# A change to a kernel

A Trainium2 kernel in raw Bass. Each change is traced through the code before it is run; then its result is given, and at the end why.

## The inputs

From the reference program:

~~~python
kernel_name = 'mk_adaln_attn_ffn_d2_seqx_r8_00ec2e'
~~~

The reference program's inputs, by name, type and shape:

~~~text
x: float32 [4, 256, 256]
fside_BxSxS_0: float32 [4, 256, 256]
cond_512: float32 [4, 64]
L0_cond_w: float32 [256]
L0_cond_u: float32 [256]
L0_attn_Wq: float32 [256, 256]
L0_attn_bq: float32 [256]
L0_attn_Wk: float32 [256, 256]
L0_attn_bk: float32 [256]
L0_attn_Wv: float32 [256, 256]
L0_attn_bv: float32 [256]
L0_attn_Wo: float32 [256, 256]
L0_attn_bo: float32 [256]
L0_cond2_w: float32 [256]
L0_cond2_u: float32 [256]
L0_ffn_W1: float32 [1024, 256]
L0_ffn_b1: float32 [1024]
L0_ffn_W2: float32 [256, 1024]
L0_ffn_b2: float32 [256]
L1_cond_w: float32 [256]
L1_cond_u: float32 [256]
L1_attn_Wq: float32 [256, 256]
L1_attn_Wk: float32 [256, 256]
L1_attn_Wv: float32 [256, 256]
L1_attn_Wb: float32 [256, 16]
L1_attn_bb: float32 [16]
L1_attn_Wo: float32 [256, 256]
L1_cond2_w: float32 [256]
L1_cond2_u: float32 [256]
L1_ffn_wg: float32 [256, 8]
L1_ffn_fc1_w: float32 [8, 256, 1024]
L1_ffn_fc1_b: float32 [8, 1024]
L1_ffn_fc2_w: float32 [8, 1024, 256]
L1_ffn_fc2_b: float32 [8, 256]
~~~

## The kernel

This version passes the check below. Parts that the changes do not touch are left out, as marked.

~~~python
from contextlib import ExitStack
import numpy as np
import concourse.bass as bass
from concourse import mybir
F32 = mybir.dt.float32
F32R = mybir.dt.float32r
BF16 = mybir.dt.bfloat16
I32 = mybir.dt.int32
ALU = mybir.AluOpType
ACT = mybir.ActivationFunctionType
AX = mybir.AxisListType
P = 128
B, T, D = 4, 256, 256
N = B * T
CT = D // P
H = 16
HD = D // H
HALF = HD // 2
QT = T // P
VW = HD + 1
NW = 2
NV = 3
GH = 4
NG = H // GH
GHS = (4, 2)
NGS = tuple(H // g for g in GHS)
HID = 1024
MT = HID // P
# ... lines 29 to 32 left out
BLK = 32
NB = P // BLK
NS = T // BLK
HQ = 4
# ... lines 37 to 42 stand in the diff
SROWS = sum(hi - lo for lo, hi in RUNS_Q) * HD
MROWS = SROWS + 2
# ... lines 45 to 52 left out
PRODUCTS = ((0, 0), (0, 1), (1, 0))
RINGS = {
# ... lines 55 to 61 stand in the diff
    ("wo", 0): ("big", ("dve",)), ("wo", 1): ("mid", ("dve",)),
    ("fc1", None): ("big", ("act",)), ("fc2", None): ("big", ("act",)),
# ... lines 64 to 69 left out
BANKS = {"big": ((0, 1, 2), (3, 4, 5)), "mid": ((0, 1), (2, 3)), "small": ((6,), (7,))}
def ring_of(step):
# ... lines 72 to 80 stand in the diff
        o += [unit] + ahead[i * len(ahead) // len(chain):(i + 1) * len(ahead) // len(chain)]
# ... lines 82 to 88 stand in the diff
         ("proj", 0, 1), ("split", 0, 1), ("wkv", 1, 0), ("scale", 1, 0), ("weigh", 0, 2), ("values", 3)]
    o += groups("scores", 0, 0) + [("minus", 0, 0), ("max", 0, 0), ("weigh", 1, 0)]
# ... lines 91 to 108 left out
    o += [("fc1", 0, m) for m in range(MT)] + [("weigh", 3, 0), ("weigh", 3, 1)]
    o += [("fc1", 1, m) for m in range(MT)] + [("wkv", 3, 2), ("scale", 3, 2), ("wkv", 3, 3), ("scale", 3, 3), ("weigh", 3, 2)]
# ... lines 111 to 157 stand in the diff
    for e in range(E - 2):
        o += [("hsplit", e, 1), ("wsplit", e + 2, 0), ("up", e + 1, 0), ("dispT", e + 2), ("hsplit", e + 1, 0), ("down", e),
# ... lines 160 to 163 left out
    return o
ORDER = make_order()
# ... lines 166 to 172 stand in the diff
            if step[0:2] == ("gate", 2):
                o.append(step)
                continue
            if ring_of(step) and any(ring_of(h) for h in held):
                o += held
                held = []
            held.append(step)
            continue
# ... lines 181 to 187 stand in the diff
DVE_ORDER = lag(ORDER)
def count_rings():
    seen = {r: 0 for r in BANKS}
    freed = {(r, s, e): 0 for r in BANKS for s in range(2) for e in ("act", "dve")}
    last = {}
    out = {}
    for step in ORDER:
# ... lines 195 to 199 left out
        slot = n % 2
        before = {}
# ... lines 202 to 204 left out
        after = {}
# ... lines 206 to 213 left out
NUMBER = {}
for _step in ORDER:
    NUMBER[_step] = sum(1 for s in NUMBER if s[0] == _step[0])
# ... lines 217 to 232 left out
def program(nc, d):
    with ExitStack() as ctx:
        def sem(name):
            return ctx.enter_context(nc.semaphore(name))
# ... lines 237 to 242 left out
        def take(n, at=None):
            if at is None:
                at, top[0] = top[0], top[0] + n
                assert top[0] <= words, (top[0], words)
            return arena[:, at:at + n]
# ... lines 248 to 254 left out
        identb = take(P // 2).bitcast(BF16)
        maskb = take(4 * P // 2).bitcast(BF16).rearrange("p (a b) -> p a b", a=4)
        QK, KQ, QK_STRICT, KQ_STRICT = range(4)
# ... lines 258 to 264 left out
        G = [v3(take(CT * N), CT) for _ in range(2)]
        wq, wk, wo = (v3(take(CT * D), CT) for _ in range(3))
# ... lines 267 to 273 left out
        stack = {}
# ... lines 275 to 285 left out
        vz = [f[:, 0:NS * Q4 * HD].rearrange("p (s q e) -> p s q e", s=NS, q=Q4) for f in vflat]
        prob = take(H * (T + P)).rearrange("p (h t) -> p h t", h=H)
        otok = v3(take(QT * D), QT)
        oT = v3(take(CT * T), CT)
# ... lines 290 to 301 left out
        later = [[take(Q4 * (T - (s + 1) * BLK)).rearrange("p (q i) -> p q i", q=Q4) for s in range(NS - 1)]
                 for _ in range(2)]
        ublk = take(NS * Q4 * BLK).rearrange("p (s q e) -> p s q e", s=NS, q=Q4)
        diag = take(BLK * BLK)
        blkA = take(BLK * BLK)
        blkX = take(BLK * BLK)
        blkT = take(BLK * BLK // 4)
# ... lines 309 to 316 stand in the diff
        def oraw(layer, b):
            return v3(oraw0 if layer == 0 else invT[b % 2], 4)
# ... lines 319 to 343 left out
        def tern_tmp(i):
# ... lines 345 to 355 stand in the diff
                n += B // 2
            return 16 * n * (1 if name == "q" else HQ)
# ... lines 358 to 376 left out
        def pair(slot):
            return psum[:, 2 * slot:2 * slot + 2, :]
# ... lines 379 to 382 left out
        def heads_of(layer, slot):
            if layer:
                return (pair(slot)[:, 0, :].rearrange("p (h t) -> p h t", h=GHS[1]),
# ... lines 386 to 395 stand in the diff
            return psum[:, 6 + slot, :]
# ... lines 397 to 402 left out
        ones_ready = sem("ones_rows_ready")
# ... lines 404 to 412 left out
        gate_ready = sem("gate_ready")
        tanh_ready = sem("tanh_ready")
# ... lines 415 to 421 stand in the diff
        tern_in = sem("ternary_abs")
# ... lines 423 to 431 left out
        blocks_ready = sem("blocks_ready")
        inv_ready = sem("inverses_ready")
        invT_ready = sem("inverses_T_ready")
        z_ready = sem("rhs_ready")
        acc_written = sem("updates_written")
        pad_ready = sem("zero_columns_ready")
# ... lines 438 to 456 left out
        def wait_done(eng, step, by):
            ring, slot, n, before, after = USE[step]
            eng.wait_ge(freed[ring, slot, by], after[by])
        def wait_pe(eng, step):
            eng.wait_ge(written[USE[step][0]], USE[step][2] + 1)
        Z_PER_B = 2 * (NS - 1)
        def z_count(b, s, half):
            return Z_PER_B * b + 2 * (s - 1) + half + 1
        def upd_count(b, s, half):
            return Z_PER_B * b + 2 * s + half + 1
        @block.sync
        def _(sp):
# ... lines 469 to 483 left out
            sp.dma_start(d["disp"][0:E * CAP, :].rearrange("(p a) c -> p a c", p=P),
                         zero.unsqueeze(1).to_broadcast([P, E * CAP // P, D])).then_inc(disp_zero, 16)
            def load_expert(e):
                for i in range(2):
                    if e >= NW:
                        sp.wait_ge(w_second[i], e - NW + 1)
                    sp.dma_start(fcw[e % NW][i], d[("fc1", "fc2")[i]][e]).then_inc(w_loaded[e % NW], 16)
            def load_dispatched(e):
                if e >= 2:
# ... lines 493 to 525 stand in the diff
                    wait_done(sp, step, "act")
                    src = mT[rows_order.index(step) % 2]
                    if kind == "max":
                        sp.dma_start(stack[name, b % 2][SROWS:MROWS, :, :], src[0:2 * QT * H, :]
                                     ).then_inc(mrows[name, b % 2], 16)
# ... lines 531 to 575 left out
        def _(pe):
            def acquire(step):
                ring, slot, n, before, after = USE[step]
                for key in before:
                    pe.wait_ge(freed[key], before[key])
                return slot
            def mm(out, lhsT, rhs, start=True, stop=True):
                return nc.tensor.matmul(out, lhsT, rhs, start=start, stop=stop)
            def wrote(step, ins):
                ins.then_inc(written[USE[step][0]], 1)
            count = {}
            for step in ORDER:
# ... lines 588 to 611 left out
                elif kind == "vproj":
# ... lines 613 to 616 left out
                    for s in range(NS):
                        for ci in range(CT):
                            tok = b * T + s * BLK
                            for hh in range(HQ):
# ... lines 621 to 666 stand in the diff
                        h = j * GHS[layer] + jj
                        mm(hi[:, jj, :], q_[0:SROWS, h, P:T], k_[0:SROWS, h, 0:T], True, False)
# ... lines 669 to 674 left out
                elif kind in ("max", "kmax"):
                    n = rows_order.index(step)
                    pe.wait_ge(mparts_ready[kind], NUMBER[step] + 1)
# ... lines 678 to 680 left out
                elif kind == "probs":
                    _, layer, b, j = step
                    par = b % 2
# ... lines 684 to 692 stand in the diff
                        h = j * GHS[layer] + jj
                        mm(hi[:, jj, :], k_[0:MROWS, h, 0:P], q_[0:MROWS, h, 0:T], True, False)
# ... lines 695 to 700 left out
                elif kind == "pv":
# ... lines 702 to 710 left out
                    for h in range(H):
                        out = two(layer, slot).rearrange("p a (g t) -> p (a g) t", g=2)[(h % 4) * 32:(h % 4) * 32 + 32, h // 4, :]
                        mm(out, val[:, h * VW:h * VW + 32], prob[:, h, 0:T], True, False)
                        at = (H + h) * VW
# ... lines 715 to 756 left out
                elif kind == "fc2":
# ... lines 758 to 764 left out
                    wrote(step, last)
# ... lines 766 to 773 stand in the diff
                            rows = slice(hh * BLK, (hh + 1) * BLK)
                            last = nc.tensor.matmul(acc(half)[rows, qq, (s + 1) * BLK:T], ublk[rows, s, q, :],
                                                    later[b % 2][s][rows, q, :], start=s == 0 and qq == 0, stop=True,
                                                    skip_group_check=True)
                    last.then_inc(acc_written, 1)
                elif kind == "solve":
# ... lines 780 to 786 stand in the diff
                    slot = acquire(step)
                    for qq in range(QP):
                        q = half * QP + qq
# ... lines 790 to 796 stand in the diff
                    pe.wait_ge(gated, NUMBER["gate", 3, B - 1] + 1)
                    slot = acquire(step)
# ... lines 799 to 805 left out
                elif kind in ("ytok", "xtok"):
                    n = step[1]
                    slot = acquire(step)
                    src = G[1] if kind == "ytok" else xT
# ... lines 810 to 862 left out
        def _(act):
            own = [0]
            def step_(ins):
                own[0] += 1
                ins.then_inc(act_own, 1)
            def settle():
                act.wait_ge(act_own, own[0])
            def filled(step):
                wait_pe(act, step)
                return USE[step][1]
            def give_back(step, ins):
                ins.then_inc(freed[USE[step][0], USE[step][1], "act"], 1)
# ... lines 875 to 879 left out
            for step in ORDER:
# ... lines 881 to 920 left out
                elif kind == "proj" and step[1] == 0:
# ... lines 922 to 928 left out
                    for o, bias in ((0, col["bq"]), (1, col["bk"])):
                        for ct in range(CT):
                            cs = slice(ct * T, (ct + 1) * T)
                            src = big(slot, o)[:, cs]
# ... lines 933 to 936 left out
                            else:
                                step_(ins)
# ... lines 939 to 949 stand in the diff
                    n = rows_order.index(step)
                    slot = filled(step)
                    if n >= 2:
                        prev = rows_order[n - 2]
                        nm = "q" if prev[0] == "max" else "kq"
                        act.wait_ge(mrows[nm, prev[2] % 2], row_count(nm, prev[1], prev[2]))
                    out = single(slot)[:, 0:P // 2].bitcast(BF16)
                    give_back(step, A(mT[n % 2][0:2 * QT * H, :], out[0:2 * QT * H, :], ACT.Copy))
                elif kind == "probs":
# ... lines 959 to 964 left out
                    scale = 1.0 if layer else SCORE_SCALE
# ... lines 966 to 1006 stand in the diff
                    slot = filled(step)
                    n = NUMBER[step]
                    if layer == 0:
                        if b:
                            wait_pe(act, ("otr", 0, b - 1))
# ... lines 1012 to 1069 left out
        def _(dve):
            V = nc.vector
            own = [0]
            def st(ins):
                own[0] += 1
                ins.then_inc(dve_own, 1)
            def settle():
                dve.wait_ge(dve_own, own[0])
            def link(ins):
                st(ins)
                settle()
            def filled(step):
                wait_pe(dve, step)
                return USE[step][1]
            def give_back(step, ins):
                ins.then_inc(freed[USE[step][0], USE[step][1], "dve"], 1)
# ... lines 1086 to 1107 left out
            for step in DVE_ORDER:
# ... lines 1109 to 1182 left out
                elif kind == "split":
                    layer, b = step[1:3]
                    n = layer * B + b
                    if layer:
                        of = step[3:4]
# ... lines 1188 to 1190 left out
                    else:
                        of, o = (1, 0), slice(0, 2)
                        wait_done(dve, ("proj", layer, b), "act")
# ... lines 1194 to 1198 left out
                        dve.wait_ge(parts_ready[i], n + 1)
                elif kind == "kscores":
# ... lines 1201 to 1212 stand in the diff
                        wait_pe(dve, ("kmax", 1, b - 1))
                        wait_done(dve, ("kscores", layer, b - 1, KG - 1), "act")
# ... lines 1215 to 1217 left out
                    V.tensor_tensor(nbias.rearrange("p (s q) -> p s q", q=Q4)[:, ss], hi, lo, ALU.add).then_inc(nbias_ready, 1)
                    if g == KG - 1:
                        dve.wait_ge(nbias_ready, NUMBER[step] + 1)
                        V.nop().then_inc(mparts_ready["kmax"], 1)
                elif kind == "scores":
                    _, layer, b, j = step
                    slot = filled(step)
                    mneg = mnegs["max"]
                    n = GHS[layer]
                    hi, lo = heads_of(layer, slot)
                    st(V.tensor_reduce(mneg[:, H + j * n:H + (j + 1) * n], hi, axis=AX.X, op=ALU.max, negate=True))
                    give_back(step, V.tensor_reduce(mneg[:, j * n:(j + 1) * n], lo, axis=AX.X, op=ALU.max, negate=True))
                elif kind == "minus":
                    _, layer, b = step
                    n = NUMBER[step]
                    mneg, mpart = mnegs["max"], mparts["max"]
# ... lines 1234 to 1254 left out
                elif kind == "wo":
# ... lines 1256 to 1259 left out
                    if layer == 0:
                        for ct in range(CT):
                            ins = V.scalar_tensor_tensor(out=y[:, ct, :], in0=src[:, ct, :],
# ... lines 1263 to 1323 left out
                elif kind == "vproj":
# ... lines 1325 to 1329 left out
                    src = pair(slot)[:, :, 0:NB * VB].rearrange("p a (s n) -> p a s n", s=NB)[:, :, :, Q4 * HD:VB]
                    dst = beta[b % 2].rearrange("p (a s q) -> p a s q", a=2, q=Q4)
                    for a in range(2):
                        ins = V.tensor_tensor(dst[:, a], src[:, a], bbb.unsqueeze(1).to_broadcast([P, NB, Q4]), ALU.add)
# ... lines 1334 to 1338 left out
                    after_give_back(step)
# ... lines 1340 to 1355 stand in the diff
                elif kind == "inverse":
                    b = step[1]
                    dve.wait_ge(inv_ready, b + 1)
                    if b >= 2:
                        wait_pe(dve, ("otr", 1, b - 2))
# ... lines 1361 to 1363 left out
                elif kind == "update":
                    _, b, s, half = step
                    qs = slice(half * QP, (half + 1) * QP)
                    dve.wait_ge(acc_written, upd_count(b, s, half))
# ... lines 1368 to 1375 stand in the diff
                            st(ins)
                elif kind == "solve":
                    _, b, s, half = step
                    slot = filled(step)
                    if b and s == 0:
                        dve.wait_ge(u_moved, 16 * HQ * NS * b)
# ... lines 1382 to 1424 left out
                    link(V.tensor_tensor(R["slot"][s], R["base"][s], pos, ALU.add))
                    link(V.tensor_tensor(tmp, R["slot"][s], tr, ALU.subtract))
# ... lines 1427 to 1435 left out
                            link(V.tensor_tensor(R["gate"][i], R["m"][i], R["tmp"][1], ALU.mult))
                            st(V.tensor_tensor(R["gate"][i], R["gate"][i], R["valid"][i], ALU.mult))
                            link(V.tensor_tensor(R["slot"][i], R["slot"][i], R["valid"][i], ALU.mult))
                        first, last, swap, gap = R["key"][0], R["key"][1], R["pos"][0], R["pos"][1]
                        st(V.tensor_tensor(first, R["slot"][0], R["slot"][1], ALU.min))
                        st(V.tensor_tensor(last, R["slot"][0], R["slot"][1], ALU.max))
                        st(V.tensor_tensor(swap, R["slot"][0], R["slot"][1], ALU.is_gt))
                        link(V.tensor_tensor(gap, R["gate"][1], R["gate"][0], ALU.subtract))
# ... lines 1444 to 1446 left out
                        st(V.tensor_tensor(R["gate"][0], R["gate"][0], gap, ALU.add))
                        link(V.tensor_tensor(R["gate"][1], R["gate"][1], gap, ALU.subtract))
# ... lines 1449 to 1486 left out
                elif kind in ("early", "late"):
# ... lines 1488 to 1490 left out
                    ins = V.scalar_tensor_tensor(out=outt[:, t, :], in0=got[i][:, t, :], scalar=R["gate"][i][:, t:t + 1],
# ... lines 1492 to 1497 left out
        def _(pool):
            own = [0]
            def link(ins):
                own[0] += 1
                ins.then_inc(pool_own, 1)
                pool.wait_ge(pool_own, own[0])
# ... lines 1504 to 1510 stand in the diff
            G_.memset(zero, 0.0).then_inc(zeroed, 1)
# ... lines 1512 to 1515 left out
            for step in ORDER:
# ... lines 1517 to 1530 left out
                elif kind == "quant":
# ... lines 1532 to 1538 stand in the diff
                    pool.wait_ge(gate_ready, NUMBER["weigh", 3, B - 1] + 1)
                    G_.memset(ublk, 0.0).then_inc(pad_ready, 1)
# ... lines 1541 to 1544 left out
                elif kind == "route":
                    wait_pe(pool, ("vproj", B - 1))
                    G_.dma_start(wgate, d["wg"]).then_inc(loaded["att1"], 16)
                elif kind == "blocks":
# ... lines 1549 to 1558 left out
                    for k in range(BLK - 1):
                        rows, w = BLK - 1 - k, k + 1
# ... lines 1561 to 1563 left out
                        ins = G_.tensor_tensor(X3[:, k + 1:BLK, 0:w], X3[:, k + 1:BLK, 0:w], tmp, ALU.add)
# ... lines 1565 to 1602 left out
    of = p // H
# ... lines 1604 to 1607 left out
    later = p[None, :] > p[:, None]
# ... lines 1609 to 1621 left out
    ct, dd, hh = np.meshgrid(np.arange(CT), np.arange(HALF), np.arange(H), indexing="ij")
# ... lines 1623 to 1634 left out
    for layer in range(2):
        for name, cols_ in (("q", perm), ("k", perm), ("v", slice(None)), ("o", slice(None))):
# ... lines 1637 to 1642 left out
    d["parts"] = nc.dram_tensor("parts", (2 * B, 2, 3, CT, P, T), BF16, kind="Internal").ap()
# ... lines 1644 to 1649 left out
~~~

## The check

Each version is built for the chip and then run in the instruction-level simulator with its race detector on. The run must end, and the outputs must be finite and agree with the reference within bounds. A version can fail by a data race, a semaphore race, a deadlock, NaN or inf, wrong values, a read of memory that it has not written, or a refusal by the build. The simulator fills memory that was never written with NaN and refuses most reads of bytes that still belong to an earlier tile.

## Change 1, to the kernel above

~~~diff
--- before.py
+++ after.py
@@ -37,6 +37,8 @@
 Q4 = H // HQ
 QP = Q4 // 2
 KG = 5
+KP = 4
+NK = 3
 VB = Q4 * HD + Q4
 RUNS_Q = ((0, 1), (0, 2), (1, 3), (0, 1))
 RUNS_K = ((0, 2), (0, 2), (0, 1), (2, 3))
@@ -55,7 +57,7 @@
     ("proj", 0): ("big", ("act", "dve")), ("proj", 1): ("mid", ("dve",)), ("vproj", None): ("mid", ("act", "dve")),
     ("scores", 0): ("big", ("dve",)), ("scores", 1): ("mid", ("dve",)),
     ("probs", 0): ("big", ("act",)), ("probs", 1): ("mid", ("act",)),
-    ("kscores", None): ("mid", ("act",)), ("kprobs", None): ("mid", ("act",)),
+    ("kscores", None): ("mid", ("act",)), ("kdiag", None): ("mid", ("act",)), ("kprobs", None): ("mid", ("act",)),
     ("pv", 0): ("big", ("act",)), ("pv", 1): ("mid", ("act",)),
     ("otr", 0): ("big", ("dve",)), ("otr", 1): ("mid", ("dve",)),
     ("oT", 0): ("big", ("act",)), ("oT", 1): ("mid", ("act",)),
@@ -72,9 +74,10 @@
     if (step[0], None) in RINGS:
         return RINGS[step[0], None]
     return RINGS.get((step[0], step[1] if len(step) > 1 else None))
-def group_blocks(g, scores):
-    blocks = {0: (7,), 1: (0, 6), 2: (1, 5), 3: (2, 4), 4: (3,)}[g]
-    return blocks if scores else tuple(sorted(NS - 1 - s for s in blocks))
+def group_blocks(g):
+    return {0: (7,), 1: (0, 6), 2: (1, 5), 3: (2, 4), 4: (3,)}[g]
+def later_blocks(g):
+    return {0: (0,), 1: (1, 6), 2: (2, 5), 3: (3, 4)}[g]
 def spread(chain, ahead):
     o = []
     for i, unit in enumerate(chain):
@@ -82,7 +85,7 @@
     return o
 def make_order():
     def groups(kind, layer, b):
-        n = KG if kind in ("kscores", "kprobs") else NGS[layer]
+        n = {"kscores": KG, "kprobs": KP}.get(kind, NGS[layer])
         return [(kind, layer, b, j) for j in range(n)]
     o = [("keys", 0), ("values", 0), ("wkv", 0, 0), ("scale", 0, 0), ("keys", 1), ("weigh", 0, 0), ("gate", 0, 0), ("values", 1), ("wkv", 0, 1), ("scale", 0, 1),
          ("proj", 0, 0), ("split", 0, 0), ("weigh", 0, 1), ("gate", 0, 1), ("keys", 2), ("keys", 3), ("values", 2), ("wkv", 0, 2), ("scale", 0, 2),
@@ -111,47 +114,36 @@
     o += [("fc2", 0, 0), ("fc2", 0, 1), ("weigh", 3, 3), ("fc2", 1, 0), ("fc2", 1, 1), ("quant",)]
     def keys_then_queries(b):
         return [("proj", 1, b, 1), ("split", 1, b, 1), ("proj", 1, b, 0), ("split", 1, b, 0)]
-    o += [("requant", 0), ("gate", 2, 0)] + keys_then_queries(0) + [("vproj", 0), ("requant", 1), ("gate", 2, 1)]
-    o += keys_then_queries(1) + [("vproj", 1), ("requant", 2), ("requant", 3)]
-    o += groups("kscores", 1, 0) + [("kmax", 1, 0)] + groups("scores", 1, 0)[:4] + groups("kprobs", 1, 0)
-    o += [("den", 0), ("blocks", 0)]
-    o += groups("scores", 1, 0)[4:] + [("minus", 1, 0), ("max", 1, 0)] + groups("kscores", 1, 1) + [("kmax", 1, 1), ("gate", 2, 2)]
-    o += groups("probs", 1, 0) + groups("kprobs", 1, 1)
-    behind = [[("proj", 1, 2, 1), ("split", 1, 2, 1)], [("proj", 1, 2, 0), ("split", 1, 2, 0)], [("vproj", 2)]]
+    o += [("requant", 0), ("gate", 2, 0)] + keys_then_queries(0) + [("qload", 0), ("vproj", 0), ("requant", 1), ("gate", 2, 1)]
+    o += keys_then_queries(1) + [("qload", 1), ("vproj", 1), ("requant", 2), ("requant", 3), ("gate", 2, 2)]
+    o += groups("kscores", 1, 0) + [("kmax", 1, 0)] + groups("scores", 1, 0)[:4] + [("kdiag", 0), ("den", 0), ("blocks", 0)]
+    o += groups("kprobs", 1, 0) + groups("scores", 1, 0)[4:] + [("minus", 1, 0), ("max", 1, 0)]
+    o += groups("kscores", 1, 1) + [("kmax", 1, 1)] + keys_then_queries(2)
+    o += groups("probs", 1, 0) + [("qload", 2), ("kdiag", 1)] + groups("kprobs", 1, 1) + [("vproj", 2)]
+    def one_each(steps):
+        return [[step] for step in steps]
+    def queries(b):
+        return one_each(groups("scores", 1, b)) + [[("minus", 1, b), ("max", 1, b)]]
+    def out(b):
+        return [[("oT", 1, b)], [("wo", 1, b), ("gate", 3, b)]]
+    p1, p2, p3 = (one_each(groups("probs", 1, b)) for b in range(1, B))
+    ahead = [queries(1) + one_each(groups("kscores", 1, 2)) + [[("kmax", 1, 2)], [("gate", 2, 3)], [("proj", 1, 3, 1), ("split", 1, 3, 1)],
+                                                             [("proj", 1, 3, 0), ("split", 1, 3, 0)], [("vproj", 3)], [("kdiag", 2)]],
+             [[("otr", 1, 0)]] + p1[:3] + [[("oT", 1, 0)]] + p1[3:6] + out(0)[1:] + p1[6:] + [[("qload", 3)]]
+             + one_each(groups("kscores", 1, 3)) + [[("kmax", 1, 3)]] + queries(2)[:4] + [[("kdiag", 3)]] + queries(2)[4:],
+             [[("otr", 1, 1)]] + p2[:3] + [[("oT", 1, 1)]] + p2[3:6] + out(1)[1:] + p2[6:] + queries(3),
+             [[("otr", 1, 2)]] + p3[:3] + [[("oT", 1, 2)]] + p3[3:6] + out(2)[1:] + p3[6:]]
     for b in range(B):
-        solve = [[("inverse", b), ("solve", b, 0, 0), ("solve", b, 0, 1)]]
+        solve = [[("inverse", b)] + ([("den", b + 1), ("blocks", b + 1)] if b + 1 < B else []) + [("solve", b, 0, 0), ("solve", b, 0, 1)]]
         for s in range(1, NS):
             solve += [[(kind, b, s - (kind == "update"), half) for half in range(2)] for kind in ("update", "solve")]
-        ahead = behind
-        later = [[g] for g in groups("scores", 1, b + 1)] if b + 1 < B else []
-        if later:
-            later[-1] += [("minus", 1, b + 1), ("max", 1, b + 1)]
-        if b + 2 < B:
-            for i, g in enumerate(groups("kscores", 1, b + 2)):
-                later.insert(2 * i + 2, [g])
-            later.append([("kmax", 1, b + 2)])
-        ahead += later
-        if b + 1 < B:
-            ahead[0][0:0] = [("den", b + 1), ("blocks", b + 1)]
-        o += sum(spread(solve, ahead), [])
+        o += sum(spread(solve, ahead[b]), [])
         if b + 2 < B:
             o += groups("kprobs", 1, b + 2)[:3]
         o += [("pv", 1, b)]
         if b + 2 < B:
             o += groups("kprobs", 1, b + 2)[3:]
-        behind = [[("otr", 1, b)]]
-        if b + 3 < B:
-            behind += [[("gate", 2, b + 3), ("proj", 1, b + 3, 1)], [("split", 1, b + 3, 1), ("proj", 1, b + 3, 0)],
-                       [("split", 1, b + 3, 0), ("vproj", b + 3)]]
-        if b + 1 < B:
-            behind += [[g] for g in groups("probs", 1, b + 1)[:4]]
-        behind += [[("oT", 1, b)]]
-        if b + 1 < B:
-            behind += [[g] for g in groups("probs", 1, b + 1)[4:6]]
-        behind += [[("wo", 1, b), ("gate", 3, b)]]
-        if b + 1 < B:
-            behind += [[g] for g in groups("probs", 1, b + 1)[6:]]
-    o += sum(behind, [])
+    o += [("otr", 1, B - 1)] + sum(out(B - 1), [])
     o += [("route",)] + [("ytok", i) for i in range(B)] + [("choice", 0), ("rank", 0), ("choice", 1), ("rank", 1)]
     o += [("xtok", i) for i in range(B)]
     o += [("wsplit", 0, 0), ("wsplit", 0, 1), ("wsplit", 1, 0), ("wsplit", 1, 1), ("dispT", 0), ("up", 0, 0), ("dispT", 1), ("hsplit", 0, 0), ("up", 0, 1)]
@@ -166,7 +158,7 @@
 def lag(order):
     o, held, solving = [], [], False
     for step in order:
-        chain = step[0] in ("inverse", "update", "solve")
+        chain = step[0] in ("inverse", "update", "solve", "den", "blocks")
         if step[0] == "inverse":
             solving = True
         if solving and not chain:
@@ -181,7 +173,7 @@
         o.append(step)
         if step[0] == "solve" and step[2] == NS - 1 or not solving:
             solving = solving and step[-1] == 0
-        if chain and step[-1] == 1 or not solving:
+        if step[0] in ("update", "solve") and step[-1] == 1 or not solving:
             o += held
             held = []
     return o + held
@@ -309,8 +301,10 @@
         invT = [take(BLK * BLK) for _ in range(2)]
         cT = take(BLK)
         beta = [take(NS * Q4) for _ in range(2)]
-        ncc = [take(NS * Q4) for _ in range(3)]
+        ncc = [take(NS * Q4) for _ in range(B)]
         nbias = take(NS * Q4)
+        stack["k", 2] = take(H * T // 2).bitcast(BF16).rearrange("p (h t) -> p h t", h=H)
+        vz.append(take(NS * Q4 * HD).rearrange("p (s q e) -> p s q e", s=NS, q=Q4))
         zz = c_["masks"][:, 0:Q4 * HD].rearrange("p (q e) -> p q e", q=Q4)
         accn = c_["masks"][:, P:P + Q4 * BLK].rearrange("p (q e) -> p q e", q=Q4)
         top[0] = max(top[0], e_end)
@@ -345,11 +339,12 @@
             return v3(tern_flat, (CT, MT)[i])
         def x_count(g, b):
             return (g - 1) * B + b + 1
+        def stack_of(name, layer, b):
+            return b % (NK if layer and name == "k" else 2)
         def stack_count(name, layer, b):
-            n = b // 2 + 1
-            if layer and name != "kq":
-                n += B // 2
-            return 16 * len(RUNS_Q) * n
+            loads = [(l, i) for l in range(layer + 1) for i in range(B) if (l, i) <= (layer, b) and (l or name != "kq")
+                     and stack_of(name, l, i) == stack_of(name, layer, b)]
+            return 16 * len(RUNS_Q) * len(loads)
         def row_count(name, layer, b):
             n = b // 2 + 1
             if layer and name == "q":
@@ -386,10 +381,13 @@
                         pair(slot)[:, 1, 0:GHS[1] * P].rearrange("p (h t) -> p h t", h=GHS[1]))
             return (wide(slot).rearrange("p a (h t) -> p (a h) t", h=2),
                     big(slot, 2).rearrange("p (h t) -> p h t", h=GH))
-        def block_cols(slot, g, s, n):
-            most = T - g * BLK
+        def block_cols(slot, most, n):
             at = 0 if n == most else 2 * most
             return pair(slot)[:, :, at:at + 2 * n].rearrange("p a (q n) -> p a q n", q=QP)
+        def score_cols(slot, g, s):
+            return block_cols(slot, T - g * BLK, (s + 1) * BLK)
+        def later_cols(slot, g, s):
+            return block_cols(slot, T - (g + 1) * BLK, T - (s + 1) * BLK)
         def acc(half):
             return psum[:, 4 + half, :].rearrange("p (q i) -> p q i", q=QP)
         def single(slot):
@@ -415,7 +413,7 @@
         gated = sem("gated")
         x_ready = sem("x_ready")
         parts_ready = [sem(f"{n}_parts_ready") for n in ("q", "k")]
-        stacked = {(o, p): sem(f"stacked_{o}{p}") for o in ("q", "k", "kq") for p in range(2)}
+        stacked = {(o, p): sem(f"stacked_{o}{p}") for o in ("q", "k", "kq") for p in range(NK if o == "k" else 2)}
         parts_stored = [sem(f"{n}_parts_stored") for n in ("q", "k")]
         mparts_ready = {k: sem(f"{k}_parts_ready") for k in ("max", "kmax")}
         mrows = {(o, p): sem(f"max_rows_{o}{p}") for o in ("q", "kq") for p in range(2)}
@@ -493,33 +491,46 @@
                     wait_pe(sp, ("dispT", e - 2))
                 sp.dma_start(dtok[e % 2], d["disp"][e * CAP:(e + 1) * CAP, :].rearrange("(s p) c -> p s c", p=P)
                              ).then_inc(dtok_loaded[e % 2], 16)
+            def load_stack(name, layer, b, i, runs):
+                at = stack_of(name, layer, b)
+                rows = d["parts"][layer * B + b, i].rearrange("a c (e h) t -> (a c e) h t", h=H)
+                r = 0
+                for lo, hi in runs:
+                    sp.dma_start(stack[name, at][r:r + (hi - lo) * HD, :, :], rows[lo * HD:hi * HD, :, :]
+                                 ).then_inc(stacked[name, at], 16)
+                    r += (hi - lo) * HD
             for step in ORDER:
                 kind = step[0]
                 if kind == "split":
                     layer, b = step[1:3]
-                    par = b % 2
                     n = layer * B + b
                     of = step[3:] or (1, 0)
                     for o in of:
                         sp.wait_ge(parts_ready[o], n + 1)
                         sp.dma_start(d["parts"][n, 1 - o].rearrange("a c p t -> p a c t"),
                                      part[:, o].rearrange("p a (c t) -> p a c t", c=CT)).then_inc(parts_stored[o], 16)
-                    for o in of:
-                        sp.wait_ge(parts_stored[o], 16 * (n + 1))
-                        if b >= 2:
-                            wait_pe(sp, ("probs", layer, b - 2, NGS[layer] - 1))
+                    if 1 in of:
+                        sp.wait_ge(parts_stored[1], 16 * (n + 1))
+                        if layer == 0 and b >= 2:
+                            wait_pe(sp, ("probs", 0, b - 2, NGS[0] - 1))
                         elif layer == 1:
-                            wait_pe(sp, ("probs", 0, b + 2, NG - 1))
-                        names = [("k", RUNS_K)] + ([("kq", RUNS_Q)] if layer else []) if o else [("q", RUNS_Q)]
-                        for name, runs in names:
-                            if name == "kq" and b == 1:
+                            wait_pe(sp, ("probs", 0, b + 2, NGS[0] - 1) if b < 2 else ("probs", 1, max(0, b - NK), NGS[1] - 1)
+                                    if b >= NK else ("fc2", 1, CT - 1))
+                        load_stack("k", layer, b, 0, RUNS_K)
+                        if layer:
+                            if b == 1:
                                 sp.wait_ge(x_ready, 2 * B)
-                            rows = d["parts"][n, 1 - o].rearrange("a c (e h) t -> (a c e) h t", h=H)
-                            r = 0
-                            for lo, hi in runs:
-                                sp.dma_start(stack[name, par][r:r + (hi - lo) * HD, :, :], rows[lo * HD:hi * HD, :, :]
-                                             ).then_inc(stacked[name, par], 16)
-                                r += (hi - lo) * HD
+                            elif b >= 2:
+                                wait_pe(sp, ("kprobs", 1, b - 2, KP - 1))
+                            load_stack("kq", layer, b, 0, RUNS_Q)
+                    if layer == 0:
+                        sp.wait_ge(parts_stored[0], 16 * (n + 1))
+                        load_stack("q", layer, b, 1, RUNS_Q)
+                elif kind == "qload":
+                    b = step[1]
+                    sp.wait_ge(parts_stored[0], 16 * (B + b + 1))
+                    wait_pe(sp, ("probs", 0, b + 2, NGS[0] - 1) if b < 2 else ("probs", 1, b - 2, NGS[1] - 1))
+                    load_stack("q", 1, b, 1, RUNS_Q)
                 elif kind in ("max", "kmax"):
                     _, layer, b = step
                     name = "q" if kind == "max" else "kq"
@@ -621,46 +632,69 @@
                                 out = pair(slot)[hh * BLK:(hh + 1) * BLK, s // NB, (s % NB) * VB:(s % NB + 1) * VB]
                                 last = mm(out, G[0][:, ci, tok:tok + BLK], wvb[:, ci, hh, :], ci == 0, ci == CT - 1)
                     wrote(step, last)
-                elif kind in ("kscores", "kprobs"):
+                elif kind == "kscores":
                     _, layer, b, g = step
-                    par = b % 2
                     if g == 0:
-                        if kind == "kscores":
-                            pe.wait_ge(stacked["kq", par], stack_count("kq", layer, b))
-                            pe.wait_ge(stacked["k", par], stack_count("k", layer, b))
-                        else:
-                            pe.wait_ge(mrows["kq", par], row_count("kq", layer, b))
-                            if b == 0:
-                                pe.wait_ge(ones_ready, 2 * (layer + 1))
-                    slot = acquire(step)
-                    q_, k_ = stack["kq", par], stack["k", par]
-                    mask = maskb[:, QK_STRICT if kind == "kscores" else KQ_STRICT, :]
-                    for s in group_blocks(g, True):
+                        pe.wait_ge(stacked["kq", b % 2], stack_count("kq", layer, b))
+                        pe.wait_ge(stacked["k", stack_of("k", layer, b)], stack_count("k", layer, b))
+                    slot = acquire(step)
+                    q_, k_ = stack["kq", b % 2], stack["k", stack_of("k", layer, b)]
+                    mask = maskb[:, QK_STRICT, :]
+                    for s in group_blocks(g):
                         n = (s + 1) * BLK
-                        cols_ = block_cols(slot, g, s, n)
+                        cols_ = score_cols(slot, g, s)
                         for q in range(Q4):
                             for hh in range(HQ):
                                 h = hh * Q4 + q
                                 out = cols_[hh * BLK:(hh + 1) * BLK, q // QP, q % QP, :]
-                                if kind == "kscores":
-                                    mm(out, q_[0:SROWS, h, s * BLK:(s + 1) * BLK], k_[0:SROWS, h, 0:n], True, False)
-                                else:
-                                    mm(out, k_[0:MROWS, h, T - n:T - n + BLK], q_[0:MROWS, h, T - n:T], True, False)
-                            at = n - BLK if kind == "kscores" else 0
+                                mm(out, q_[0:SROWS, h, s * BLK:(s + 1) * BLK], k_[0:SROWS, h, 0:n], True, False)
                             for hh in range(HQ):
                                 rows = slice(hh * BLK, (hh + 1) * BLK)
-                                last = mm(cols_[rows, q // QP, q % QP, at:at + BLK], identb[:, rows], mask[:, rows], False, True)
+                                last = mm(cols_[rows, q // QP, q % QP, n - BLK:n], identb[:, rows], mask[:, rows], False, True)
+                    wrote(step, last)
+                elif kind == "kdiag":
+                    b = step[1]
+                    pe.wait_ge(mrows["kq", b % 2], row_count("kq", 1, b))
+                    if b == 0:
+                        pe.wait_ge(ones_ready, 2 + NK)
+                    slot = acquire(step)
+                    q_, k_ = stack["kq", b % 2], stack["k", stack_of("k", 1, b)]
+                    mask = maskb[:, KQ_STRICT, :]
+                    for a in range(2):
+                        for m in range(BLK // 2):
+                            s, q = divmod(a * BLK // 2 + m, Q4)
+                            for hh in range(HQ):
+                                h = hh * Q4 + q
+                                cols_ = slice(s * BLK, (s + 1) * BLK)
+                                mm(pair(slot)[hh * BLK:(hh + 1) * BLK, a, m * BLK:(m + 1) * BLK], k_[0:MROWS, h, cols_],
+                                   q_[0:MROWS, h, cols_], m == 0, False)
+                        for hh in range(HQ):
+                            rows = slice(hh * BLK, (hh + 1) * BLK)
+                            last = mm(pair(slot)[rows, a, :].rearrange("p (m i) -> p m i", i=BLK), identb[:, rows],
+                                      mask[:, rows].unsqueeze(1).to_broadcast([P, BLK // 2, BLK]), False, True)
+                    wrote(step, last)
+                elif kind == "kprobs":
+                    _, layer, b, g = step
+                    slot = acquire(step)
+                    q_, k_ = stack["kq", b % 2], stack["k", stack_of("k", layer, b)]
+                    for s in later_blocks(g):
+                        cols_ = later_cols(slot, g, s)
+                        for q in range(Q4):
+                            for hh in range(HQ):
+                                h = hh * Q4 + q
+                                last = mm(cols_[hh * BLK:(hh + 1) * BLK, q // QP, q % QP, :],
+                                          k_[0:MROWS, h, s * BLK:(s + 1) * BLK], q_[0:MROWS, h, (s + 1) * BLK:T])
                     wrote(step, last)
                 elif kind == "scores":
                     _, layer, b, j = step
                     par = b % 2
                     if j == 0:
                         pe.wait_ge(stacked["q", par], stack_count("q", layer, b))
-                        pe.wait_ge(stacked["k", par], stack_count("k", layer, b))
+                        pe.wait_ge(stacked["k", stack_of("k", layer, b)], stack_count("k", layer, b))
                         if i == 0:
                             pe.wait_ge(casts_ready, 2)
                     slot = acquire(step)
-                    q_, k_ = stack["q", par], stack["k", par]
+                    q_, k_ = stack["q", par], stack["k", stack_of("k", layer, b)]
                     mask = maskb[:, QK, :]
                     hi, lo = heads_of(layer, slot)
                     for jj in range(GHS[layer]):
@@ -684,9 +718,9 @@
                     if j == 0:
                         pe.wait_ge(mrows["q", par], row_count("q", layer, b))
                         if b == 0:
-                            pe.wait_ge(ones_ready, 2 * (layer + 1))
-                    slot = acquire(step)
-                    q_, k_ = stack["q", par], stack["k", par]
+                            pe.wait_ge(ones_ready, 2 + NK * layer)
+                    slot = acquire(step)
+                    q_, k_ = stack["q", par], stack["k", stack_of("k", layer, b)]
                     mask = maskb[:, KQ, :]
                     hi, lo = heads_of(layer, slot)
                     for jj in range(GHS[layer]):
@@ -766,8 +800,10 @@
                 elif kind == "update":
                     _, b, s, half = step
                     wait_done(pe, ("solve", b, s, half), "dve")
-                    if b == 0 and s == 0:
-                        pe.wait_ge(pad_ready, 1)
+                    if s == 0:
+                        wait_done(pe, ("kprobs", 1, b, KP - 1), "act")
+                        if b == 0:
+                            pe.wait_ge(pad_ready, 1)
                     for qq in range(QP):
                         q = half * QP + qq
                         for hh in range(HQ):
@@ -780,7 +816,6 @@
                     _, b, s, half = step
                     if s == 0:
                         pe.wait_ge(invT_ready, b + 1)
-                        wait_done(pe, ("kprobs", 1, b, KG - 1), "act")
                         wait_done(pe, ("vproj", b), "act")
                     else:
                         pe.wait_ge(z_ready, z_count(b, s, half))
@@ -790,7 +825,7 @@
                         n = s * Q4 + q
                         for hh in range(HQ):
                             rows = slice(hh * BLK, (hh + 1) * BLK)
-                            rhs = zz[rows, q, :] if s else vz[b % NV][rows, 0, q, :]
+                            rhs = zz[rows, q, :] if s else vz[b][rows, 0, q, :]
                             last = mm(single(slot)[rows, qq * HD:(qq + 1) * HD], invT[b % 2][rows, n * BLK:(n + 1) * BLK], rhs)
                     wrote(step, last)
                 elif kind == "route":
@@ -939,11 +974,9 @@
                 elif kind == "vproj":
                     b = step[1]
                     slot = filled(step)
-                    if b >= NV:
-                        act.wait_ge(z_ready, z_count(b - NV, NS - 1, 1))
-                    else:
+                    if b < NV:
                         wait_pe(act, ("pv", 0, B - 1))
-                    give_back(step, A(vz[b % NV].rearrange("p (a s) q e -> p a s (q e)", a=2),
+                    give_back(step, A(vz[b].rearrange("p (a s) q e -> p a s (q e)", a=2),
                                       pair(slot)[:, :, 0:NB * VB].rearrange("p a (s n) -> p a s n", s=NB)[:, :, :, 0:Q4 * HD],
                                       ACT.Copy))
                 elif kind in ("max", "kmax"):
@@ -966,41 +999,35 @@
                     hi, lo = heads_of(layer, slot)
                     step_(A(prob[:, hs, 0:T], hi, ACT.Exp, scale=scale))
                     give_back(step, A(prob[:, hs, T:T + P], lo, ACT.Exp, scale=scale))
+                elif kind == "kdiag":
+                    b = step[1]
+                    slot = filled(step)
+                    if b:
+                        act.wait_ge(blocks_ready, b)
+                    else:
+                        act.wait_ge(gate_ready, NUMBER["weigh", 3, B - 1] + 1)
+                    give_back(step, A(diag, pair(slot).rearrange("p a n -> p (a n)"), ACT.Exp))
                 elif kind == "kprobs":
                     _, layer, b, g = step
                     slot = filled(step)
-                    if g == 0:
-                        if b >= 2:
-                            act.wait_ge(acc_written, upd_count(b - 2, NS - 2, 1))
-                        if b:
-                            act.wait_ge(blocks_ready, b)
-                        else:
-                            act.wait_ge(gate_ready, NUMBER["weigh", 3, B - 1] + 1)
-                            wait_pe(act, ("fc2", 1, CT - 1))
-                    for at, s in enumerate(group_blocks(g, False)):
-                        n = T - s * BLK
-                        src = block_cols(slot, g, NS - 1 - s, n)
-                        dst = diag[:, s * Q4 * BLK:(s + 1) * Q4 * BLK].rearrange("p (a q i) -> p a q i", a=2, q=QP)
-                        ins = A(dst, src[:, :, :, 0:BLK], ACT.Exp)
-                        if s < NS - 1:
-                            step_(ins)
-                            ins = A(later[b % 2][s].rearrange("p (a q) i -> p a q i", a=2), src[:, :, :, BLK:n], ACT.Exp)
-                        if at == len(group_blocks(g, False)) - 1:
+                    if g == 0 and b >= 2:
+                        act.wait_ge(acc_written, upd_count(b - 2, NS - 2, 1))
+                    for s in later_blocks(g):
+                        ins = A(later[b % 2][s].rearrange("p (a q) i -> p a q i", a=2), later_cols(slot, g, s), ACT.Exp)
+                        if s == later_blocks(g)[-1]:
                             give_back(step, ins)
                         else:
                             step_(ins)
                 elif kind == "kscores":
                     _, layer, b, g = step
                     slot = filled(step)
-                    if g == 0 and b >= 3:
-                        act.wait_ge(z_ready, z_count(b - 3, NS - 1, 1))
                     act.wait_ge(nbias_ready, NUMBER[step] + 1)
-                    for s in group_blocks(g, True):
-                        cols_ = block_cols(slot, g, s, (s + 1) * BLK)
+                    for s in group_blocks(g):
+                        cols_ = score_cols(slot, g, s)
                         for q in range(Q4):
                             n = s * Q4 + q
                             s_ = cols_[:, q // QP, q % QP, :]
-                            ins = A(s_, s_, ACT.Exp, bias=nbias[:, n:n + 1], accum_out=ncc[b % 3][:, n:n + 1])
+                            ins = A(s_, s_, ACT.Exp, bias=nbias[:, n:n + 1], accum_out=ncc[b][:, n:n + 1])
                     give_back(step, ins)
                 elif kind == "pv":
                     _, layer, b = step
@@ -1201,12 +1228,12 @@
                     _, layer, b, g = step
                     slot = filled(step)
                     mneg = mnegs["kmax"].rearrange("p (s q) -> p s q", q=Q4)
-                    blocks = group_blocks(g, True)
+                    blocks = group_blocks(g)
                     ss = slice(blocks[0], blocks[-1] + 1, max(1, blocks[-1] - blocks[0]))
                     hi, lo = (mparts["kmax"][:, i * NS * Q4:(i + 1) * NS * Q4].rearrange("p (q s) -> p s q", q=Q4)[:, ss]
                               for i in range(2))
                     for s in blocks:
-                        st(V.tensor_reduce(mneg[:, s].rearrange("p (a q) -> p a q", a=2), block_cols(slot, g, s, (s + 1) * BLK),
+                        st(V.tensor_reduce(mneg[:, s].rearrange("p (a q) -> p a q", a=2), score_cols(slot, g, s),
                                            axis=AX.X, op=ALU.max, negate=True))
                     settle()
                     if g == 0 and b:
@@ -1340,16 +1367,16 @@
                 elif kind == "den":
                     b = step[1]
                     wait_done(dve, ("kscores", 1, b, KG - 1), "act")
-                    link(V.tensor_scalar_max(ncc[b % 3], ncc[b % 3], 1e-20))
-                    link(V.reciprocal(ncc[b % 3], ncc[b % 3]))
-                    link(V.scalar_tensor_tensor(out=ncc[b % 3], in0=ncc[b % 3], scalar=-1.0, in1=beta[b % 2], op0=ALU.mult,
+                    link(V.tensor_scalar_max(ncc[b], ncc[b], 1e-20))
+                    link(V.reciprocal(ncc[b], ncc[b]))
+                    link(V.scalar_tensor_tensor(out=ncc[b], in0=ncc[b], scalar=-1.0, in1=beta[b % 2], op0=ALU.mult,
                                                 op1=ALU.mult))
                 elif kind == "blocks":
                     b = step[1]
                     if b:
                         dve.wait_ge(inv_ready, b)
-                    wait_done(dve, ("kprobs", 1, b, KG - 1), "act")
-                    st(V.transpose(cT, ncc[b % 3]))
+                    wait_done(dve, ("kdiag", b), "act")
+                    st(V.transpose(cT, ncc[b]))
                     st(V.transpose(blkA.rearrange("p (i j) -> p i j", i=BLK), diag.rearrange("p (n i) -> p i n", i=BLK)))
                     settle()
                     V.nop().then_inc(blocks_ready, 1)
@@ -1368,8 +1395,8 @@
                     link(V.transpose(accn[:, qs], acc(half)[:, :, (s + 1) * BLK:(s + 2) * BLK]))
                     for q in range(half * QP, (half + 1) * QP):
                         n = (s + 1) * Q4 + q
-                        ins = V.scalar_tensor_tensor(out=zz[:, q], in0=accn[:, q, 0:HD], scalar=ncc[b % 3][:, n:n + 1],
-                                                     in1=vz[b % NV][:, s + 1, q], op0=ALU.mult, op1=ALU.add)
+                        ins = V.scalar_tensor_tensor(out=zz[:, q], in0=accn[:, q, 0:HD], scalar=ncc[b][:, n:n + 1],
+                                                     in1=vz[b][:, s + 1, q], op0=ALU.mult, op1=ALU.add)
                         if q % QP:
                             ins.then_inc(z_ready, 1)
                         else:
@@ -1504,7 +1531,7 @@
             RED = bass.bass_isa.ReduceOp
             G_ = nc.gpsimd
             def ones_rows(layer):
-                for par in range(2):
+                for par in range(NK if layer else 2):
                     two = stack["k", par][SROWS:MROWS, :, :].rearrange("p h t -> p (h t)").bitcast(F32)
                     G_.memset(two, TWO_BF16_ONES).then_inc(ones_ready, 1)
                     pool.wait_ge(ones_ready, 2 * layer + par + 1)
@@ -1532,7 +1559,7 @@
                     pool.wait_ge(amax_in, 1)
                     G_.partition_all_reduce(small[:, 65:66], small[:, 64:65], P, RED.max).then_inc(amax_out, 1)
                     pool.wait_ge(amax_out, 1)
-                elif kind == "split" and step[1:] == (1, 0, 0):
+                elif kind == "qload" and step[1] == 0:
                     wait_done(pool, ("fc2", 1, CT - 1), "act")
                     pool.wait_ge(parts_ready[0], B + 1)
                     ones_rows(1)
~~~

### Trace

1. The hunks in order:
   - Constants: KP=4 and NK=3 are added.
   - RINGS: `kdiag` joins "mid", freed by act.
   - Blocks: `group_blocks` loses its flag; `later_blocks` is new.
   - `make_order`: adds `qload` and `kdiag`, moves `gate 2`, and rewrites the per-batch `ahead` lists.
   - `lag`: `den` and `blocks` become chain steps.
   - Memory: four `ncc`, a third k stack, a fourth `vz`.
   - Counts: `stack_of` and a recounted `stack_count`. Columns: `score_cols`, `later_cols`. Semaphore: `stacked["k",2]`.
   - SP: `load_stack` is factored out; layer 1's q load moves to `qload`.
   - PE: `kprobs` splits into `kdiag` (diagonal blocks) and `kprobs` (later blocks). The update waits for kprobs; solve drops that wait.
   - ACT: a diag copy by one Exp; z_ready and fc2 waits are dropped.
   - DVE: ncc and vz are indexed by b; `blocks` waits on kdiag.
   - Pool: `ones_rows(1)` covers three stacks and runs at `qload 0`.

2. Column maps.
   - `later_cols`: g=0, s=0 has n=most=224, width 448. g=1 gives s=1 192 (0..384) and s=6 32 at 384..448. g=2 gives 320 plus 64·2 at 320..448. g=3 gives 256 plus 192, so 448. All are under 512.
   - `score_cols`: g=0 is 512; g=1 is s=6 at 448 and s=0 at 448..512.
   - `later_blocks` covers s=0..6 once, and `later[..][s]` holds Q4·(T-(s+1)·32), the same n. The maps close.

3. kdiag PSUM. For a in 0,1 and m in 0..15, `s, q = divmod(a*16+m, 4)`; the output is columns m·32 of bank a, quadrant hh.
   - Does `m == 0` as start lose later columns? Only the first matmul in each bank × quadrant has start. The Trainium skill (PSUM) states that it clears bits over the whole bank in the quadrants written, and that a matmul without it overwrites where the bit is clear. So m=1..15 overwrite, and the mask matmul over all 512 columns adds.
   - The mask rhs is [128,16,32] with a zero step, N=512, one bank. `identb[:, rows]` against `mask[:, rows]` yields the 32×32 block as before.
   - Does a group check object? The group is opened per bank × quadrant and closed by the mask with stop=True. The update matmuls that carry `skip_group_check` instead stop each time and then continue. The passing kscores closes a group over a subset of its columns, so tracking by exact pattern is unlikely.
   - ACT flattens the two banks into `diag` (1024 columns), in n=(s,q) order, as DVE's transpose expects.

4. k stack counts. at=0: loads (0,0),(0,2),(1,0),(1,3), so layer 1 b=0 waits 3·64=192 and b=3 waits 256. at=1: (0,1),(0,3),(1,1) gives 192. at=2: (1,2) gives 64. The incrementing DMAs use the same `stack_of`. q at b=2 is 4·64. These agree.

5. Overwrites of the stacks.
   - k b=0,1 wait for probs(0,b+2), the last layer-0 reader. b=3 waits probs(1,0,7); kscores, kdiag, kprobs and scores of batch 0 precede it on PE. Matmuls complete in program order.
   - kq b=2 waits kprobs(1,0,3) and b=3 waits kprobs(1,1,3), both earlier in ORDER.
   - q: qload 2 waits probs(1,0,7) and qload 3 waits probs(1,1,7), which sits just before it in `ahead[1]`.
   - Max rows of q and kq are stored by SP after the load for the same b, hence after those waits.

6. Could `parts_stored[0]` have two DMAs in flight? The layer-1 sequence is split 0, qload 0, split 1, qload 1, split 2, qload 2, split 3, qload 3. SP waits the full 16·(5+b) before the next store, so no.

7. Ones rows. Pool waits 3, 4, 5 in turn; kdiag b=0 and probs(1,0) wait `2 + NK` = 5. Who writes rows 96..97 of stack k2? This memset, before kdiag reads `k_[0:MROWS]`. Does it run over overlay bytes still in use? It waits for fc2's ACT release and `parts_ready[0]` ≥ 5, but precedes the gate_ready wait used for `ublk`. The layout of that overlay is left out; the printed lines show no conflict.

8. Removed ACT waits.
   - kprobs b=0 lost `wait_pe(... fc2 ...)`. ACT itself drains fc2(1,1) earlier in its own order ("big", act). gate_ready moved to kdiag 0, which precedes kprobs 0.
   - kscores lost z_ready for ncc: four separate ncc remove the reuse.
   - vproj 3 writes a fresh `vz[3]`, after kdiag 0's gate wait on ACT.

9. diag and blocks reuse. kdiag(b) on ACT waits `blocks_ready` ≥ b, after DVE's transposes of diag settle. kdiag 1 follows blocks 0, kdiag 2 lies in `ahead[0]` after blocks 1, and kdiag 3 in `ahead[1]` after blocks 2. `blocks(b)` waits kdiag(b)'s release and inv_ready ≥ b. No cycle forms here.

10. den and blocks now precede solve(b,0). Could pool's next block inversion overwrite what `inverse(b)` still reads? pool waits blocks_ready, which follows linked den operations issued after inverse. The code already trusts completion in order: in `update`, only the second of two writes raises z_ready. The Trainium skill states strict FIFO for VectorE. This closes.

11. `lag`. ("den",1) is appended at once and triggers no flush; update and solve with half 1 flush. kscores(1,b+1), needed by den(b+1), was flushed in an earlier batch, or was never held for b+1=1. A second ring step flushes held work, so otr's DVE part is released by the first probs, before PE's oT. gate(2,3) skips ahead in the list, but no gate 3 step precedes it, so NUMBER still matches the increment order. beta[0], written by vproj 2, follows den 0; beta[1], written by vproj 3, follows den 1.

12. Update and solve. `update` s=0 waits kprobs(1,b,3) on ACT before reading `later`; solve s=0 reads only invT and vz, and waits for invT_ready and vproj.

13. Space grows by 2048+512+32 words, about 10 KiB a partition, inside an overlay bounded by `max(top[0], e_end)`. The total cannot be formed from printed lines.

14. Weighing: no printed line fails. The riskiest new access is the third k stack in the overlay; the wait on fc2 for its load, and fc2's release plus parts_ready for its ones rows, close it as far as shown. The forecast is a pass, with the left-out overlay layout as the main doubt.

Verdict before the run: it passes the check (chance of passing: 70 in 100).

### Result

The version deadlocked.

~~~text
DeadlockException: Deadlock detected!
simulate(): machine quiescent with 11 timeline(s) still parked — deadlock:
  Core 0: DVE waits for PE, PE waits for DVE.
  Core 0: DVE is stuck at I-8789 (StreamTranspose, kernel.py:1395): updates_written (Sem176) is 6 and must be >= 7. PE I-3130 (Matmult, kernel.py:811) would add 1, but comes 9 instructions after I-3120, where PE is stuck; 49 more instructions would add to it.
  Core 0: PE is stuck at I-3120 (EventSemaphore, just before kernel.py:714): max_parts_ready (Sem154) is 5 and must be >= 6. DVE I-8805 (TensorTensor, kernel.py:1269) would add 1, but comes 10 instructions after I-8789, where DVE is stuck; 2 more instructions would add to it.
  Core 0: PL is stuck at I-10097 (EventSemaphore, just before kernel.py:1582): blocks_ready (Sem172) is 2 and must be >= 3. DVE I-8955 (EventSemaphore, just before kernel.py:1409) would add 1, but comes 93 instructions after I-8789, where DVE is stuck; 1 more instruction would add to it.
  Core 0: SP is stuck at I-
~~~

## Trying a fix

DVE waits at `update` (0, 3, 0) for `updates_written` 7; PE waits at `("max", 1, 1)` for `max_parts_ready` 6, which `minus` gives. The message is cut at SP. The chain has 15 units and `ahead[0]` 20, so `spread` puts index 8, `[minus, max]` alone, between `solve` 3 and `update` 3. `scores` 7 was flushed by the pair before, so `held` is only `minus`, which has no ring. The ring step `max` therefore flushes nothing, and `lag` keeps `minus` behind an update that PE issues after `max`. `queries` set this off: the old order had `minus` and `max` in the unit of the last `scores`, a ring step whose presence makes `max` flush both. A repair must restore that unit; it cures all three batches and leaves `lag` alone.

~~~diff
--- before.py
+++ after.py
@@ -124,5 +124,5 @@
         return [[step] for step in steps]
     def queries(b):
-        return one_each(groups("scores", 1, b)) + [[("minus", 1, b), ("max", 1, b)]]
+        return one_each(groups("scores", 1, b)[:-1]) + [[("scores", 1, b, NGS[1] - 1), ("minus", 1, b), ("max", 1, b)]]
     def out(b):
         return [[("oT", 1, b)], [("wo", 1, b), ("gate", 3, b)]]
~~~

With 19 units in `ahead[0]`, index 7 holds `scores` 7, `minus` and `max`, so `lag` releases `minus` before `update` 3. In batches 1 and 2 the unit falls after the last solve, where nothing is held. The last `kscores` is released before `kmax`, and `otr` is released before `oT`. The slices of `queries(2)` still fit. No count or space changes. What remains is a fault in the unsimulated later batches, such as a race over reused blocks; a pass is likely. Chance of passing: 80 in 100.

The patched version passed the check.

The run confirms the cause and the cure: `minus` now precedes `update` 3 in DVE's order (the patched version was not run on a chip). "it cures all three batches" is too wide: before the patch, batches 1 and 2 already had `minus` after the last solve, so only batch 0 stalled. "A repair must restore that unit" is too strict as well: any order in which DVE issues `minus` before `update` 3 would end this wait, for instance by a change to `lag`. That `minus` has no ring rests on left-out `RINGS` lines. The change is kept; the shorter lists shift other entries' places between chain units.

## Why change 1 failed

PE and DVE each run their stream in order, so a step that PE waits on may not stand on DVE behind a chain step that PE feeds later. This comes from the code. Before the change, `later[-1] += [("minus", 1, b + 1), ("max", 1, b + 1)]` protected it. The Trainium skill (PSUM) gives VectorE strict FIFO and TensorE matmuls in program order, so a chip would hang too (not run).

The trace in hindsight. Step 11 failed. It said "A second ring step flushes held work" and applied it to `otr`, never to `minus`, which can be held with no ring step before `max`. It did not ask which DVE step each PE wait in ORDER needs. Its words that `otr` is "released by the first `probs`" are also wrong, though harmless: `spread` puts `otr` alone between two chain units, so the chain pair that follows releases it. Step 14's "no printed line fails" falls with step 11. Step 1 listed the rewritten `ahead` lists, but no step ran `spread` with numbers.

The printed code was nearly enough. The boundaries `i * 20 // 15` give the slices 6:8 and 8:9, and the second isolates one entry. That `minus` has no ring is the one point left to `RINGS` lines not printed; its handler takes no slot in the lines shown.

Step 9's "No cycle forms here" is true of the reuse of `diag` and the blocks that it traces; it says nothing of `minus`. Step 10's conclusion stands: the patched version keeps `den` and `blocks` before `solve(b,0)` and passed with the race detector on.

To carry over. When a change re-cuts the list that `spread` deals out, compute every slice boundary and run `lag` on it. For each step PE waits on, check that DVE does not hold its producer behind a chain step whose own input PE issues only after that wait.
